# A change to a kernel

A Trainium2 kernel in Tile for eight cores. Each change is traced through the code before it is run; then its result is given, and at the end why.

## The inputs

From the reference program:

~~~python
kernel_name = 'mk_adaln_ffn_d1_seqx_r4_b1276e'
~~~

The reference program's inputs, by name, type and shape, before any split over the cores:

~~~text
x: bfloat16 [4, 512, 512]
fside_BxSxS_0: bfloat16 [4, 512, 512]
cond_512: bfloat16 [4, 128]
L0_cond_w: bfloat16 [512]
L0_cond_u: bfloat16 [512]
L0_ffn_gate_w: bfloat16 [32, 512]
L0_ffn_bias_corr: bfloat16 [32]
L0_ffn_up_w: bfloat16 [32, 256, 512]
L0_ffn_down_w: bfloat16 [32, 512, 256]
L0_ffn_shared_up_w: bfloat16 [1024, 512]
L0_ffn_shared_down_w: bfloat16 [512, 1024]
~~~

## The kernel

This version passes the check below. Lines that stand in the diff are not repeated here, as marked.

~~~python
import numpy as np
from concourse import mybir
import concourse.bass as bass
A = mybir.AluOpType
AF = mybir.ActivationFunctionType
BF = mybir.dt.bfloat16
F16 = mybir.dt.float16
F32 = mybir.dt.float32
I32 = mybir.dt.int32
ALL = [list(range(8))]
CORES = ("core_a", "core_b", "hbm")
E30 = float(np.exp(np.float32(30.0)))
LN_FLOOR = float(np.log(1e-8))
NT = 2048
DUMP = NT + 1
def input_shard_spec():
    return {
        "x": (("core_a", "core_b"), "hbm", None),
        "fside_BxSxS_0": (("core_a", "core_b"), None, None),
        "cond_512": (("core_a", "core_b"), None),
        "L0_ffn_up_w": (CORES, None, None),
        "L0_ffn_down_w": (CORES, None, None),
    }
def _consts():
    p = np.arange(128)
# ... lines 26 to 45 stand in the diff
    half[1, :, :256] = 255 - np.arange(256)
    half[1, :, 256] = 1
    half[0, :, 257] = 1
    return cb, ch, cf, half
def kernel(tc, ins, outs):
    nc = tc.nc
    out = outs[0]
    ins = {k: v[tuple(slice(None) for _ in v.shape)] for k, v in ins.items()}
    cb_np, ch_np, cf_np, half_np = _consts()
    cb_d = nc.inline_tensor(cb_np.astype(mybir.dt.np(BF)), name="cb")
    ch_d = nc.inline_tensor(ch_np.astype(np.float16), name="ch")
    cf_d = nc.inline_tensor(cf_np.astype(np.float32), name="cf")
    half_d = nc.inline_tensor(half_np.astype(np.float32), name="halfc")
    x, fs, cond = ins["x"], ins["fside_BxSxS_0"], ins["cond_512"]
    w_i, u_i = ins["L0_cond_w"], ins["L0_cond_u"]
    gate, bias = ins["L0_ffn_gate_w"], ins["L0_ffn_bias_corr"]
    up_w, dn_w = ins["L0_ffn_up_w"], ins["L0_ffn_down_w"]
    sup, sdn = ins["L0_ffn_shared_up_w"], ins["L0_ffn_shared_down_w"]
    PE, ACT, DVE, POOL = (
        mybir.EngineType.PE, mybir.EngineType.Activation, mybir.EngineType.DVE, mybir.EngineType.Pool,
    )
    with (
        tc.sbuf_pool(name="sb", bufs=1) as sb,
        tc.psum_pool(name="ps", bufs=1) as ps,
        tc.tile_pool(name="dr", bufs=1, space=bass.MemoryType.DRAM) as dr,
        tc.manual_schedule(engines={PE, ACT, DVE, POOL, mybir.EngineType.SP}),
    ):
        nc.scalar.preload_act_table_set("natural_log_exp_and_others")
        pid = nc.sync.partition_id()
        hsel = nc.sync.snap(pid % 2)
        fo = sb.tile([128, 2, 512], BF, name="fo")
        fm = sb.tile([128, 2, 512], BF, name="fm")
# ... lines 78 to 84 stand in the diff
        gw = sb.tile([32, 512], BF, name="gw")
        bias_b = sb.tile([128, 32], BF, name="bias_b")
        nc.scalar.dma_start(out=cond_b[:], in_=cond.to_broadcast([128, 128]))
        nc.scalar.dma_start(out=wu[0:4, :], in_=w_i.rearrange("(c p) -> c p", p=128))
        nc.scalar.dma_start(out=cb[:], in_=cb_d[:, :])
        nc.sync.dma_start(
            out=fo[:], in_=fs[0, bass.ds((1 - hsel) * 256, 256), :].rearrange("(a p) d -> p a d", p=128)
        )
        nc.sync.dma_start(out=hc[:], in_=half_d[bass.ds(hsel, 1), :, :].rearrange("o p f -> (o p) f"))
        nc.sync.dma_start(
            out=fm[:], in_=fs[0, bass.ds(hsel * 256, 256), :].rearrange("(a p) d -> p a d", p=128)
        )
        nc.sync.dma_start(out=xs[:], in_=x[0].rearrange("(a p) d -> p a d", p=128))
        nc.gpsimd.dma_start(out=wu[4:8, :], in_=u_i.rearrange("(c p) -> c p", p=128))
        nc.gpsimd.dma_start(out=gw[:], in_=gate[:, :])
        nc.gpsimd.dma_start(out=bias_b[:], in_=bias.unsqueeze(0).to_broadcast([128, 32]))
        ident, nlater, ones_b = cb[:, 0:128], cb[:, 128:256], cb[:, 256:384]
        sup_n = sb.tile([128, 8, 512], BF, name="sup_n")
        sdn_n = sb.tile([128, 4, 1024], BF, name="sdn_n")
        up_n = [sb.tile([128, 2, 512], BF, name=f"up_n{e}") for e in range(4)]
        dn_n = [sb.tile([128, 4, 256], BF, name=f"dn_n{e}") for e in range(4)]
        nc.sync.dma_start(out=sup_n[:], in_=sup[:, :].rearrange("(a p) d -> p a d", p=128))
        for e in range(4):
# ... lines 108 to 114 stand in the diff
        zer = sb.tile([128, 2, 512], BF, name="zer")
        wrm = sb.tile([128, 256], BF, name="wrm")
        nc.vector.memset(wrm[:], 0.0)
        w_ps = ps.tile([128, 256], F32, name="w_ps", tag="tr", bufs=2)
        for q in range(12):
            nc.tensor.matmul(w_ps[:], lhsT=wrm[:, 0:128], rhs=wrm[:], start=True, stop=True)
        nc.gpsimd.memset(zer[:], 0.0)
        for q in range(8):
            nc.sync.dma_start(
                out=part[1 + 256 * q : 257 + 256 * q, :].rearrange("(a p) d -> p a d", p=128), in_=zer[:]
            )
        nc.sync.dma_start(out=part[DUMP : DUMP + 256, :].rearrange("(a p) d -> p a d", p=128), in_=zer[:])
        nc.sync.dma_start(out=yd[DUMP : DUMP + 256, :].rearrange("(a p) d -> p a d", p=128), in_=zer[:])
        s0 = sb.tile([128, 4], F32, name="s0")
        tfv = sb.tile([128, 1], F32, name="tfv")
        mixv = sb.tile([128, 2], F32, name="mixv")
        lmix = sb.tile([128, 2], F32, name="lmix")
        ewc = sb.tile([128, 4], F32, name="ewc")
        ucol = sb.tile([128, 4], F32, name="ucol")
        lndc = sb.tile([128, 4], F32, name="lndc")
        dcol = sb.tile([128, 4], F32, name="dcol")
        nc.vector.reduce_sum(out=s0[:, 0:1], in_=cond_b[:], axis=mybir.AxisListType.X)
        nc.vector.tensor_scalar(out=s0[:, 1:2], in0=s0[:, 0:1], scalar1=-1.0, scalar2=80.0, op0=A.mult, op1=A.min)
        nc.scalar.activation(s0[:, 2:3], s0[:, 1:2], AF.Exp)
        wu_ps = ps.tile([128, 8], BF, name="wu_ps", tag="sm")
        nc.tensor.transpose(wu_ps[:], wu[:], ident[0:8, 0:8])
        nc.scalar.activation(ewc[:], wu_ps[:, 0:4], AF.Exp)
        nc.vector.tensor_scalar(out=s0[:, 3:4], in0=s0[:, 2:3], scalar1=1.0, scalar2=None, op0=A.add)
        nc.vector.reciprocal(tfv[:], s0[:, 3:4])
        nc.vector.tensor_scalar(out=mixv[:, 0:1], in0=tfv[:], scalar1=0.5, scalar2=0.5, op0=A.mult, op1=A.add)
        nc.vector.tensor_scalar(out=mixv[:, 1:2], in0=tfv[:], scalar1=0.2, scalar2=0.8, op0=A.mult, op1=A.add)
        nc.scalar.activation(lmix[:], mixv[:], AF.Ln)
        nc.vector.tensor_copy(out=ucol[:], in_=wu_ps[:, 4:8])
        nc.vector.tensor_scalar(out=lndc[:], in0=ewc[:], scalar1=-1.0, scalar2=lmix[:, 0:1], op0=A.mult, op1=A.add)
# ... lines 149 to 156 stand in the diff
        k_ps = ps.tile([128, 4, 256], BF, name="k_ps", tag="st", bufs=3)
        x_ps = ps.tile([128, 4, 256], BF, name="x_ps", tag="st", bufs=3)
        kmn = sb.tile([128, 2, 512], BF, name="kmn")
        xcl = sb.tile([128, 2, 512], BF, name="xcl")
        def flip(dst, src):
            for c in range(4):
                for a in range(2):
                    nc.tensor.transpose(
# ... lines 165 to 173 stand in the diff
        carF = sb.tile([128, 4, 2], F32, name="carF")
        fb = sb.tile([128, 2, 4, 2, 256], F32, name="fb", tag="b16b")
        fw, bw = fb[:, 0], fb[:, 1]
        src = sb.tile([128, 4, 2, 256], F32, name="src")
        own = sb.tile([128, 4, 2, 256], F32, name="own")
        work = sb.tile([128, 2, 4, 256], F32, name="work")
        lsg, eu = work[:, 0], work[:, 1]
        zz = sb.tile([128, 4, 256], F32, name="zz")
        y32 = sb.tile([128, 4, 256], F32, name="y32")
        y16 = sb.tile([128, 4, 256], BF, name="y16")
        kc = sb.tile([128, 4, 256], BF, name="kc")
        gT = sb.tile([128, 4, 32], F32, name="gT")
        def d_arg(c):
            nc.vector.scalar_tensor_tensor(arg[:, c, :], ko_ps[:, c, :], 30.0, jl[:, c, :], A.min, A.add)
            nc.scalar.activation(pw[:, c, :], arg[:, c, :], AF.Exp, accum_out=car[:, c, 1:2])
        def d_car(c0):
            for c in (c0, c0 + 1):
                nc.vector.scalar_tensor_tensor(
                    arg[:, c, :], pw[:, c, :], 1.0, ko_ps[:, c, :], A.mult, A.mult, accum_out=car[:, c, 0:1]
                )
            cs = slice(c0, c0 + 2)
            nc.vector.tensor_scalar(out=carF[:, cs], in0=car[:, cs], scalar1=hc[:, 256:257], scalar2=None, op0=A.mult)
            nc.vector.scalar_tensor_tensor(
                bw[:, cs, :, 255], car[:, cs], hc[:, 257:258], dcol[:, cs].unsqueeze(2).to_broadcast([128, 2, 2]),
                A.mult, A.mult,
            )
        def a_exp(c0):
            cs = slice(c0, c0 + 2)
            nc.scalar.activation(src[:, cs, 1, :], km_ps[:, cs, :], AF.Exp)
            nc.scalar.copy(kc[:, cs, :], k_ps[:, cs, :])
            for c in (c0, c0 + 1):
                nc.scalar.activation(eu[:, c, :], k_ps[:, c, :], AF.Exp, bias=ucol[:, c : c + 1])
        def a_lsg(c0):
            cs = slice(c0, c0 + 2)
            nc.scalar.activation(lsg[:, cs], x_ps[:, cs], AF.Exp, scale=-1.0)
# ... lines 209 to 217 stand in the diff
                A.mult, A.add,
            )
        def scan_b(c, n):
            nc.vector.tensor_tensor_scan(
                bw[:, c, n, 254::-1], src[:, c, n, 255:0:-1], dcol[:, c : c + 1].to_broadcast([128, 255]),
                bw[:, c, n, 255:256], A.add, A.mult,
            )
        sums = {}
# ... lines 226 to 233 stand in the diff
            nc.vector.scalar_tensor_tensor(zz[:, c, :], arg[:, c, :], LN_FLOOR, lsg[:, c, :], A.max, A.add)
            nc.scalar.activation(zz[:, c, :], zz[:, c, :], AF.Exp, scale=-1.0, bias=lmix[:, 1:2])
        def d_y(c):
            nc.vector.tensor_tensor(out=y32[:, c, :], in0=sums[c, 0][:], in1=zz[:, c, :], op=A.mult)
            for a in range(2):
                nc.tensor.matmul(
                    lg_ps[:, a, :], lhsT=y32[:, c, a * 128 : a * 128 + 128], rhs=gT[:, c, :],
                    start=(c == 0 and a == 0), stop=(c == 3 and a == 1), skip_group_check=True,
                )
            nc.scalar.copy(y16[:, c, :], y32[:, c, :])
        def y_flip(c):
            if c == 0:
                yst[0] = ps.tile([128, 2, 512], BF, name="y_ps", tag="st", bufs=3)
            for a in range(2):
                nc.tensor.transpose(
                    yst[0][:, a, c * 128 : c * 128 + 128], y16[:, c, a * 128 : a * 128 + 128], ident
                )
        supT = sb.tile([128, 4, 1024], BF, name="supT")
        sdnT = sb.tile([128, 8, 512], BF, name="sdnT")
        upT = [sb.tile([128, 4, 256], BF, name=f"upT{e}") for e in range(4)]
        dnT = [sb.tile([128, 2, 512], BF, name=f"dnT{e}") for e in range(4)]
        def evict(eng, dst, tp):
            if eng is nc.scalar:
                nc.scalar.copy(dst, tp)
            else:
                nc.vector.tensor_copy(out=dst, in_=tp)
        def w_sup(c, eng=nc.scalar):
            tp = ps.tile([128, 1024], BF, name="tp", tag="tr", bufs=2)
            for q in range(8):
                nc.tensor.transpose(tp[:, q * 128 : q * 128 + 128], sup_n[:, q, c * 128 : c * 128 + 128], ident)
            evict(eng, supT[:, c, :], tp[:])
        def w_sdn(q2, eng=nc.scalar):
            tp = ps.tile([128, 2, 512], BF, name="tp", tag="tr", bufs=2)
            for q in range(2):
                for c in range(4):
                    hq = 2 * q2 + q
                    nc.tensor.transpose(
                        tp[:, q, c * 128 : c * 128 + 128], sdn_n[:, c, hq * 128 : hq * 128 + 128], ident
                    )
            evict(eng, sdnT[:, 2 * q2 : 2 * q2 + 2, :], tp[:])
        def w_up(e, eng=nc.scalar):
            tp = ps.tile([128, 4, 256], BF, name="tp", tag="tr", bufs=2)
            for c in range(4):
                for h in range(2):
                    nc.tensor.transpose(
                        tp[:, c, h * 128 : h * 128 + 128], up_n[e][:, h, c * 128 : c * 128 + 128], ident
                    )
            evict(eng, upT[e][:], tp[:])
        def w_dn(e, eng=nc.scalar):
            tp = ps.tile([128, 2, 512], BF, name="tp", tag="tr", bufs=2)
            for h in range(2):
                for c in range(4):
                    nc.tensor.transpose(
                        tp[:, h, c * 128 : c * 128 + 128], dn_n[e][:, c, h * 128 : h * 128 + 128], ident
# ... lines 288 to 296 stand in the diff
        for c in range(4):
            nc.tensor.transpose(g_ps[:, c, :], gw[:, c * 128 : c * 128 + 128], ident[0:32, 0:32])
# ... lines 299 to 345 stand in the diff
        wsend = sb.tile([128, 8, 2, 4], F32, name="wsend")
        r1 = sb.tile([128, 2, 32], F32, name="r1")
        sc = sb.tile([128, 2, 32], F32, name="sc")
# ... lines 349 to 374 stand in the diff
        for a in range(2):
            nc.vector.max(mx[:, a, :], gs[:, a, :])
        nc.vector.tensor_tensor(out=gm[:], in0=gs[:], in1=mx[:, :, 3:4].to_broadcast([128, 2, 8]), op=A.is_ge)
        nc.vector.tensor_tensor(
            out=mk[:].rearrange("p a (g q) -> p (a g) q", q=4), in0=scc[:].rearrange("p a g q -> p (a g) q"),
            in1=gm[:].rearrange("p a g -> p (a g)").unsqueeze(2).to_broadcast([128, 16, 4]), op=A.mult,
        )
        nc.vector.tensor_tensor(
            out=mk[:], in0=mk[:], in1=cf[:, 0:32].unsqueeze(1).to_broadcast([128, 2, 32]), op=A.add
        )
        mx2 = sb.tile([128, 2, 8], F32, name="mx2")
        wt = sb.tile([128, 2, 32], F32, name="wt")
        wsum = sb.tile([128, 2], F32, name="wsum")
        for a in range(2):
            nc.vector.max(mx2[:, a, :], mk[:, a, :])
        for a in range(2):
            nc.vector.scalar_tensor_tensor(
                wt[:, a, :], mk[:, a, :], mx2[:, a, 3:4], sc[:, a, :], A.is_ge, A.mult, accum_out=wsum[:, a : a + 1]
            )
        nc.vector.tensor_scalar(out=wsum[:], in0=wsum[:], scalar1=1e-20, scalar2=None, op0=A.add)
        nc.vector.reciprocal(wsum[:], wsum[:])
        for a in range(2):
            nc.vector.tensor_scalar(
                out=wsend[:, :, a, :], in0=wt[:, a, :].rearrange("p (s e) -> p s e", e=4),
                scalar1=wsum[:, a : a + 1], scalar2=2.5, op0=A.mult, op1=A.mult,
            )
        ccx = tc.collective(replica_groups=ALL, shared_outs=[yd[:], wall[:]], sems=2)
        with ccx as cc:
            incy = 0
            nc.scalar.copy(ysend[:, 0, :], yst[0][:, 0, :])
            nc.scalar.copy(ysend[:, 1, :], yst[0][:, 1, :])
            incy += cc.remote_dma_broadcast_einops(
                ydv[:, :, 0, :], ysend[:, 0, :], remote_sem=cc.sems[0], repeat="R p d -> S p R d"
            )
            incw = cc.remote_dma_broadcast_einops(
                wall[:].rearrange("p r a e -> p r (a e)"), wsend[:].rearrange("p s a e -> p s (a e)"),
                remote_sem=cc.sems[1], rearrange="R p S f -> S p R f",
            )
            incy += cc.remote_dma_broadcast_einops(
                ydv[:, :, 1, :], ysend[:, 1, :], remote_sem=cc.sems[0], repeat="R p d -> S p R d"
            )
            cc.wait_inc(cc.sems[1], incw, acquire=[wall[:]])
            cc.wait_inc(cc.sems[0], incy, acquire=[yd[:]])
        hsh = sb.tile([128, 8, 256], BF, name="hsh")
        def s_up(q2):
            h_ps = ps.tile([128, 2, 256], F32, name="h_ps", tag="st", bufs=3)
            for q in range(2):
                hq = 2 * q2 + q
                for c in range(4):
                    nc.tensor.matmul(
                        h_ps[:, q, :], lhsT=supT[:, c, hq * 128 : hq * 128 + 128], rhs=y16[:, c, :],
                        start=(c == 0), stop=(c == 3),
                    )
# ... lines 428 to 442 stand in the diff
        pb = sb.tile([128, 4, 16], BF, name="pb")
        un = sb.tile([128, 4, 16], F32, name="un")
        nc.vector.tensor_scalar(out=mb[:], in0=wT, scalar1=0.0, scalar2=None, op0=A.is_gt)
# ... lines 446 to 455 stand in the diff
        nc.vector.tensor_tensor(out=posi[:].rearrange("p i e -> p e i"), in0=pos_ps[:], in1=un[:], op=A.add)
        pf = posi[:].rearrange("p i e -> p (i e)")
# ... lines 458 to 505 stand in the diff
        wsl = sb.tile([128, 8], F32, name="wsl")
# ... lines 507 to 515 stand in the diff
        def s_down(a):
            acc[a] = ps.tile([128, 512], F32, name=f"acc{a}", tag=f"acc{a}")
            for hq in range(8):
                nc.tensor.matmul(
                    acc[a][:], lhsT=hsh[:, hq, a * 128 : a * 128 + 128], rhs=sdnT[:, hq, :],
                    start=(hq == 0), stop=False,
# ... lines 522 to 559 stand in the diff
                        o_ps[:], lhsT=he[e][:, q, h * 128 : h * 128 + 128], rhs=dnT[e][:, q, :],
                        start=(q == 0), stop=(q == 1),
                    )
                ye = sb.tile([128, 512], BF, name="ye", bufs=8)
                nc.scalar.activation(ye[:], o_ps[:], AF.Copy, scale=wsl[:, j : j + 1])
                it = nc.gpsimd.indirect_dma_start(
                    out=part[:], out_offset=bass.IndirectOffsetOnAxis(ap=idx[:, j : j + 1], axis=0),
                    in_=ye[:], in_offset=None, compute_op=A.add,
                )
# ... lines 569 to 586 stand in the diff
        rcv = sb.tile([128, 2, 8, 512], BF, name="rcv", tag="b16b")
        pv = part[1 : NT + 1, :].rearrange("(s a p) d -> a p s d", s=8, a=2)
        fin = sb.tile([128, 2, 512], BF, name="fin")
        allf = sb.tile([128, 8, 2, 512], BF, name="allf")
        with tc.collective(replica_groups=ALL, shared_outs=[rcv[:], allf[:]], shared_ins=[], sems=4) as cc:
            for a in range(2):
                inc = cc.remote_dma_broadcast_einops(
# ... lines 594 to 604 stand in the diff
                    nc.tensor.matmul(acc[a][:], lhsT=ident, rhs=rcv[:, a, r, :], start=False, stop=(r == 7))
                nc.scalar.copy(fin[:, a, :], acc[a][:])
                inc = cc.remote_dma_broadcast_einops(
                    allf[:, :, a, :], fin[:, a, :], remote_sem=cc.sems[2 + a], repeat="R p d -> S p R d"
                )
                cc.wait_inc(cc.sems[2 + a], inc, acquire=[allf[:, :, a, :]])
        ov = out.rearrange("b (h a p) d -> a p (b h) d", h=2, a=2)
        for a in range(2):
            nc.sync.dma_start(out=ov[a], in_=allf[:, :, a, :])
~~~

## The check

Each version is built for the chip and then run in the instruction-level simulator with its race detector on. The run must end, and the outputs must be finite and agree with the reference within bounds. A version can fail by a data race, a semaphore race, a deadlock, NaN or inf, wrong values, a read of memory that it has not written, or a refusal by the build. The simulator fills memory that was never written with NaN and refuses most reads of bytes that still belong to an earlier tile. Tile gives a tile its slot at its first write; tiles of one tag take their slots in the order in which the code first writes them, while other ready work may be reordered; a deadlock over slots is found when the kernel is built.

## Change 1, to the kernel above

~~~diff
--- before.py
+++ after.py
@@ -26,20 +26,19 @@
     ident = np.eye(128)
     notlater = -(p[:, None] >= p[None, :]).astype(np.float64)
     cb = np.concatenate([ident, notlater, np.ones((128, 128))], 1)
-    iota = np.concatenate([np.arange(32), np.arange(8)])[None].repeat(128, 0)
-    tok = (np.arange(16)[None, :, None] * 128 + p[:, None, None] + 1).repeat(32, 2).reshape(128, 512)
+    hi = np.arange(32).repeat(4)[None].repeat(128, 0)
+    lo = np.arange(8).repeat(4)[None].repeat(128, 0)
+    tok = (np.arange(16)[None, :, None] * 128 + p[:, None, None] + 1).repeat(4, 2).reshape(128, 64)
     sel = np.zeros((128, 4, 128))
     for g in range(4):
-        for q in range(128):
-            sel[q, g, g * 32 + q % 32] = 1
-    blk = np.zeros((128, 2, 4, 8))
-    for q in range(128):
-        blk[q, :, q // 32, :] = 1
-    ch = np.concatenate([iota, tok, sel.reshape(128, 512), blk.reshape(128, 64)], 1)
+        sel[p, g, g * 32 + p // 4] = 1
+    blk = np.zeros((128, 16, 4))
+    blk[p, :, p % 4] = 1
+    ch = np.concatenate([hi, lo, sel.reshape(128, 512), blk.reshape(128, 64), tok], 1)
     tiny = -(np.arange(32) + 1) * 1e-30
     reset = np.ones((4, 16))
     reset[:, 0] = 0
-    dump = DUMP + p[:, None] + 128 * (np.arange(8) % 2)[None, :]
+    dump = DUMP + p[:, None] + 128 * (np.arange(8) // 4)[None, :]
     cf = np.concatenate([tiny[None].repeat(128, 0), reset.reshape(1, 64).repeat(128, 0), dump], 1)
     half = np.zeros((2, 128, 258))
     half[0, :, :256] = np.arange(256)
@@ -78,7 +77,8 @@
         xs = sb.tile([128, 2, 512], BF, name="xs")
         hc = sb.tile([128, 258], F32, name="hc")
         cb = sb.tile([128, 384], BF, name="cb_s")
-        ch = sb.tile([128, 1128], F16, name="ch_s")
+        ch = sb.tile([128, 736], F16, name="ch_s")
+        val = sb.tile([128, 2, 64], F16, name="val")
         cf = sb.tile([128, 104], F32, name="cf_s")
         cond_b = sb.tile([128, 128], BF, name="cond_b")
         wu = sb.tile([8, 128], BF, name="wu")
@@ -108,7 +108,8 @@
             nc.sync.dma_start(out=up_n[e][:], in_=up_w[e].rearrange("(a p) d -> p a d", p=128))
             nc.sync.dma_start(out=dn_n[e][:], in_=dn_w[e].rearrange("(a p) d -> p a d", p=128))
         nc.sync.dma_start(out=cf[:], in_=cf_d[:, :])
-        nc.sync.dma_start(out=ch[:], in_=ch_d[:, :])
+        nc.sync.dma_start(out=ch[:], in_=ch_d[:, 0:736])
+        nc.sync.dma_start(out=val[:, 0, :], in_=ch_d[:, 736:800])
         nc.sync.dma_start(out=sdn_n[:], in_=sdn[:, :].rearrange("(a p) d -> p a d", p=128))
         yd = dr.tile([NT + 1 + 256, 512], BF, name="yd")
         part = dr.tile([NT + 1 + 256, 512], BF, name="part")
@@ -149,8 +150,10 @@
         nc.vector.tensor_scalar(out=lndc[:], in0=lndc[:], scalar1=-1e4, scalar2=None, op0=A.max)
         nc.scalar.activation(dcol[:], lndc[:], AF.Exp)
         jl = sb.tile([128, 4, 256], F32, name="jl")
-        for c in range(2):
-            nc.gpsimd.tensor_scalar(out=jl[:, c, :], in0=hc[:, 0:256], scalar1=lndc[:, c : c + 1], scalar2=None, op0=A.mult)
+        def d_jl(c, eng):
+            eng.tensor_scalar(out=jl[:, c, :], in0=hc[:, 0:256], scalar1=lndc[:, c : c + 1], scalar2=None, op0=A.mult)
+        d_jl(0, nc.vector)
+        d_jl(1, nc.vector)
         idf = sb.tile([128, 128], F32, name="idf")
         ko_ps = ps.tile([128, 4, 256], BF, name="ko_ps", tag="tr", bufs=2)
         km_ps = ps.tile([128, 4, 256], BF, name="km_ps", tag="st", bufs=3)
@@ -165,9 +168,6 @@
                         dst[:, c, a * 128 : a * 128 + 128], src[:, a, c * 128 : c * 128 + 128], ident
                     )
         flip(ko_ps, fo)
-        nc.vector.tensor_scalar(out=kmn[:], in0=fm[:], scalar1=30.0, scalar2=None, op0=A.min)
-        flip(km_ps, kmn)
-        flip(k_ps, fm)
         arg = sb.tile([128, 4, 256], F32, name="arg")
         pw = sb.tile([128, 4, 256], F32, name="pw")
         car = sb.tile([128, 4, 2], F32, name="car")
@@ -209,9 +209,12 @@
             nc.scalar.activation(lsg[:, cs], lsg[:, cs], AF.Ln, bias=1.0)
         def p_src(c):
             nc.gpsimd.tensor_tensor(out=src[:, c, 0, :], in0=src[:, c, 1, :], in1=kc[:, c, :], op=A.mult)
+        def p_eu(c):
+            nc.gpsimd.tensor_scalar(out=eu[:, c, :], in0=eu[:, c, :], scalar1=E30, scalar2=None, op0=A.min)
         def p_own(c):
-            nc.gpsimd.tensor_scalar(out=own[:, c, 1, :], in0=eu[:, c, :], scalar1=E30, scalar2=None, op0=A.min)
-            nc.gpsimd.tensor_tensor(out=own[:, c, 0, :], in0=own[:, c, 1, :], in1=kc[:, c, :], op=A.mult)
+            nc.gpsimd.tensor_tensor(out=own[:, c, 0, :], in0=eu[:, c, :], in1=kc[:, c, :], op=A.mult)
+        def p_add(c):
+            nc.gpsimd.tensor_tensor(out=own[:, c, 1, :], in0=eu[:, c, :], in1=fw[:, c, 1, :], op=A.add)
         def scan_f(c, n):
             nc.vector.tensor_tensor_scan(
                 fw[:, c, n, :], dcol[:, c : c + 1].to_broadcast([128, 256]), src[:, c, n, :], carF[:, c, n : n + 1],
@@ -226,8 +229,9 @@
         def add_up(c, n):
             t = ps.tile([128, 256], F32, name=f"sum{n}", tag=f"acc{n}")
             sums[c, n] = t
-            for q, part_ in enumerate((own, fw, bw)):
-                nc.tensor.matmul(t[:], lhsT=idf[:], rhs=part_[:, c, n, :], start=(q == 0), stop=(q == 2))
+            terms = (own, bw) if n else (own, fw, bw)
+            for q, term in enumerate(terms):
+                nc.tensor.matmul(t[:], lhsT=idf[:], rhs=term[:, c, n, :], start=(q == 0), stop=(q == len(terms) - 1))
         lg_ps = ps.tile([128, 2, 32], F32, name="lg_ps", tag="sm")
         yst = {}
         def d_zz(c):
@@ -288,9 +292,13 @@
                     )
             evict(eng, dnT[e][:], tp[:])
         d_arg(0)
+        nc.vector.tensor_scalar(out=kmn[:], in0=fm[:], scalar1=30.0, scalar2=None, op0=A.min)
+        flip(km_ps, kmn)
+        flip(k_ps, fm)
         d_arg(1)
-        for c in range(2, 4):
-            nc.gpsimd.tensor_scalar(out=jl[:, c, :], in0=hc[:, 0:256], scalar1=lndc[:, c : c + 1], scalar2=None, op0=A.mult)
+        d_jl(2, nc.gpsimd)
+        d_jl(3, nc.gpsimd)
+        nc.gpsimd.tensor_copy(out=idf[:], in_=ident)
         nc.vector.tensor_scalar(out=xcl[:], in0=xs[:], scalar1=-80.0, scalar2=None, op0=A.max)
         flip(x_ps, xcl)
         g_ps = ps.tile([128, 4, 32], BF, name="g_ps", tag="tr", bufs=2)
@@ -299,47 +307,45 @@
         d_car(0)
         a_exp(0)
         p_src(0)
-        p_src(1)
-        nc.gpsimd.tensor_copy(out=idf[:], in_=ident)
-        p_own(0)
-        p_own(1)
+        p_eu(0)
         scan_f(0, 1)
         scan_b(0, 1)
+        p_add(0)
+        p_own(0)
+        p_src(1)
+        p_eu(1)
         d_arg(2)
         d_arg(3)
         a_lsg(0)
         nc.scalar.copy(gT[:], g_ps[:])
         a_exp(2)
-        p_src(2)
-        p_src(3)
-        p_own(2)
-        p_own(3)
+        add_up(0, 1)
         scan_f(0, 0)
         scan_b(0, 0)
-        for c in range(4):
+        nc.scalar.activation(arg[:, 0, :], sums[0, 1][:], AF.Ln)
+        add_up(0, 0)
+        d_car(2)
+        a_lsg(2)
+        for c in range(1, 4):
+            scan_f(c, 1)
+            p_add(c)
+            p_own(c)
+            if c < 3:
+                p_src(c + 1)
+                p_eu(c + 1)
+            scan_b(c, 1)
+            d_zz(c - 1)
             add_up(c, 1)
             nc.scalar.activation(arg[:, c, :], sums[c, 1][:], AF.Ln)
-            if c == 0:
-                add_up(0, 0)
-                d_car(2)
-                d_zz(0)
-            else:
-                scan_f(c, 0)
-                d_zz(c)
-                scan_b(c, 0)
-                add_up(c, 0)
-            if c == 0:
-                a_lsg(2)
-            if c < 3:
-                scan_f(c + 1, 1)
-                d_y(c)
-                scan_b(c + 1, 1)
-                y_flip(c)
-                if c >= 1:
-                    w_sup(c - 1)
-            else:
-                d_y(c)
-                y_flip(c)
+            scan_f(c, 0)
+            d_y(c - 1)
+            scan_b(c, 0)
+            y_flip(c - 1)
+            w_sup(c - 1)
+            add_up(c, 0)
+        d_zz(3)
+        d_y(3)
+        y_flip(3)
         ysend = sb.tile([128, 2, 512], BF, name="ysend")
         ydv = yd[1 : NT + 1, :].rearrange("(r a p) d -> p r a d", r=8, a=2)
         wall = sb.tile([128, 8, 2, 4], F32, name="wall")
@@ -349,26 +355,23 @@
         scc = sb.tile([128, 2, 8, 4], F32, name="scc")
         nc.vector.tensor_scalar(out=r1[:], in0=lg_ps[:], scalar1=-1.0, scalar2=80.0, op0=A.mult, op1=A.min)
         nc.scalar.activation(r1[:], r1[:], AF.Exp)
-        nc.vector.tensor_scalar(out=r1[:], in0=r1[:], scalar1=1.0, scalar2=None, op0=A.add)
-        nc.vector.reciprocal(sc[:], r1[:])
+        nc.scalar.activation(r1[:], r1[:], AF.Ln, bias=1.0)
+        nc.scalar.activation(sc[:], r1[:], AF.Exp, scale=-1.0)
         nc.vector.tensor_tensor(
             out=scc[:].rearrange("p a g q -> p a (g q)"), in0=sc[:],
             in1=bias_b[:].unsqueeze(1).to_broadcast([128, 2, 32]), op=A.add,
         )
         hi = sb.tile([128, 16, 2], F32, name="hi")
-        lo = sb.tile([128, 16, 2], F32, name="lo")
+        pr = sb.tile([128, 16, 2], F32, name="pr")
+        g1 = sb.tile([128, 16], F32, name="g1")
+        g2 = sb.tile([128, 16], F32, name="g2")
+        gs = sb.tile([128, 2, 8], F32, name="gs")
         sv = scc[:].rearrange("p a g (h z) -> p (a g) h z", z=2)
         nc.vector.tensor_tensor(out=hi[:], in0=sv[:, :, :, 0], in1=sv[:, :, :, 1], op=A.max)
-        nc.vector.tensor_tensor(out=lo[:], in0=sv[:, :, :, 0], in1=sv[:, :, :, 1], op=A.min)
-        g1 = sb.tile([128, 16], F32, name="g1")
-        g2 = sb.tile([128, 16], F32, name="g2")
-        g3 = sb.tile([128, 16], F32, name="g3")
-        gs = sb.tile([128, 2, 8], F32, name="gs")
-        nc.vector.tensor_tensor(out=g1[:], in0=hi[:, :, 0], in1=hi[:, :, 1], op=A.max)
-        nc.vector.tensor_tensor(out=g2[:], in0=hi[:, :, 0], in1=hi[:, :, 1], op=A.min)
-        nc.vector.tensor_tensor(out=g3[:], in0=lo[:, :, 0], in1=lo[:, :, 1], op=A.max)
-        nc.vector.tensor_tensor(out=g2[:], in0=g2[:], in1=g3[:], op=A.max)
-        nc.vector.tensor_tensor(out=gs[:].rearrange("p a g -> p (a g)"), in0=g1[:], in1=g2[:], op=A.add)
+        nc.vector.tensor_tensor(out=pr[:], in0=sv[:, :, :, 0], in1=sv[:, :, :, 1], op=A.add)
+        nc.vector.tensor_tensor(out=g1[:], in0=hi[:, :, 0], in1=hi[:, :, 1], op=A.add)
+        nc.vector.tensor_tensor(out=g2[:], in0=pr[:, :, 0], in1=pr[:, :, 1], op=A.max)
+        nc.vector.tensor_tensor(out=gs[:].rearrange("p a g -> p (a g)"), in0=g1[:], in1=g2[:], op=A.max)
         mx = sb.tile([128, 2, 8], F32, name="mx")
         gm = sb.tile([128, 2, 8], F32, name="gm")
         mk = sb.tile([128, 2, 32], F32, name="mk")
@@ -428,15 +431,11 @@
             hr = sb.tile([128, 2, 256], BF, name="hr", bufs=2)
             nc.scalar.activation(hr[:], h_ps[:], AF.Relu)
             nc.gpsimd.tensor_tensor(out=hsh[:, 2 * q2 : 2 * q2 + 2, :], in0=hr[:], in1=hr[:], op=A.mult)
-        w_sup(2)
         w_sup(3)
-        w_up(0, nc.vector)
+        w_up(0)
         w_dn(0, nc.vector)
+        w_up(1, nc.vector)
         s_up(0)
-        s_up(1)
-        s_up(2)
-        s_up(3)
-        w_up(1)
         wv = wall[:].rearrange("p r a e -> p (r a) e")
         wT = wall[:].rearrange("p r a e -> p e (r a)")
         mb = sb.tile([128, 4, 16], BF, name="mb")
@@ -446,10 +445,15 @@
         nc.vector.tensor_tensor_scan(
             pb[:].rearrange("p e i -> p (e i)"), cf[:, 32:96], mb[:].rearrange("p e i -> p (e i)"), 0.0, A.mult, A.add
         )
+        nc.gpsimd.tensor_copy(out=val[:, 1, :], in_=wv.rearrange("p i e -> p (i e)"))
         nc.vector.tensor_scalar(out=un[:], in0=wT, scalar1=0.0, scalar2=1024.0, op0=A.is_le, op1=A.mult)
         pos_ps = ps.tile([128, 4, 16], F32, name="pos_ps", tag="sm")
         nc.tensor.matmul(pos_ps[:], lhsT=nlater, rhs=mb[:], start=True, stop=False)
         nc.tensor.matmul(pos_ps[:], lhsT=ones_b, rhs=pb[:], start=False, stop=True)
+        s_up(1)
+        s_up(2)
+        w_dn(1)
+        w_up(2)
         posi = sb.tile([128, 16, 4], I32, name="posi")
         ab = sb.tile([128, 2, 64], I32, name="ab")
         ah = sb.tile([128, 2, 64], F16, name="ah")
@@ -458,48 +462,45 @@
         nc.vector.tensor_scalar(out=ab[:, 1, :], in0=pf, scalar1=7, scalar2=None, op0=A.bitwise_and)
         nc.vector.tensor_scalar(out=ab[:, 0, :], in0=pf, scalar1=3, scalar2=None, op0=A.arith_shift_right)
         nc.vector.tensor_copy(out=ah[:], in_=ab[:])
-        oa = sb.tile([128, 64, 32], F16, name="oa")
-        ob = sb.tile([128, 64, 8], F16, name="ob")
-        rb = sb.tile([128, 16, 2, 32], F16, name="rb")
-        w16 = sb.tile([128, 64], F16, name="w16")
-        nc.gpsimd.tensor_copy(out=w16[:], in_=wv.rearrange("p i e -> p (i e)"))
+        oa = sb.tile([128, 16, 32, 4], F16, name="oa")
+        ob = sb.tile([128, 16, 8, 4], F16, name="ob")
+        rb = sb.tile([128, 2, 16, 8, 4], F16, name="rb")
         nc.vector.tensor_tensor(
-            out=ob[:], in0=ah[:, 1, :].unsqueeze(2).to_broadcast([128, 64, 8]),
-            in1=ch[:, 32:40].unsqueeze(1).to_broadcast([128, 64, 8]), op=A.is_equal,
-        )
-        nc.gpsimd.tensor_tensor(
-            out=rb[:, :, 0, :], in0=ob[:].rearrange("p (i e) b -> p i (e b)", i=16),
-            in1=ch[:, 40:552].rearrange("p (i f) -> p i f", i=16), op=A.mult,
-        )
+            out=ob[:], in0=ah[:, 1, :].rearrange("p (i e) -> p i e", e=4).unsqueeze(2).to_broadcast([128, 16, 8, 4]),
+            in1=ch[:, 128:160].rearrange("p (b e) -> p b e", e=4).unsqueeze(1).to_broadcast([128, 16, 8, 4]),
+            op=A.is_equal,
+        )
+        for s in range(2):
+            nc.vector.tensor_tensor(
+                out=rb[:, s], in0=ob[:],
+                in1=val[:, s, :].rearrange("p (i e) -> p i e", e=4).unsqueeze(2).to_broadcast([128, 16, 8, 4]),
+                op=A.mult,
+            )
         for q in range(2):
-            sl = slice(32 * q, 32 * q + 32)
+            sl = slice(8 * q, 8 * q + 8)
             nc.vector.tensor_tensor(
-                out=oa[:, sl, :], in0=ah[:, 0, sl].unsqueeze(2).to_broadcast([128, 32, 32]),
-                in1=ch[:, 0:32].unsqueeze(1).to_broadcast([128, 32, 32]), op=A.is_equal,
-            )
-        for i2 in range(2):
-            isl = slice(8 * i2, 8 * i2 + 8)
-            nc.vector.tensor_tensor(
-                out=rb[:, isl, 1, :].rearrange("p i (e b) -> p i e b", e=4),
-                in0=ob[:].rearrange("p (i e) b -> p i e b", i=16)[:, isl],
-                in1=w16[:].rearrange("p (i e) -> p i e", i=16)[:, isl].unsqueeze(3).to_broadcast([128, 8, 4, 8]),
-                op=A.mult,
-            )
+                out=oa[:, sl],
+                in0=ah[:, 0, 32 * q : 32 * q + 32].rearrange("p (i e) -> p i e", e=4).unsqueeze(2).to_broadcast([128, 8, 32, 4]),
+                in1=ch[:, 0:128].rearrange("p (a e) -> p a e", e=4).unsqueeze(1).to_broadcast([128, 8, 32, 4]),
+                op=A.is_equal,
+            )
+        s_up(3)
+        w_dn(2)
         t_ps = ps.tile([128, 64], F32, name="t_ps", tag="sm")
         for i in range(16):
             nc.tensor.matmul(
-                t_ps[:], lhsT=oa[:, 4 * i : 4 * i + 4, :].rearrange("p e a -> p (e a)"),
-                rhs=rb[:, i].rearrange("p s f -> p (s f)"), start=(i == 0), stop=(i == 15),
-            )
-        tm = sb.tile([128, 2, 4, 2, 4], F16, name="tm")
+                t_ps[:], lhsT=oa[:, i].rearrange("p a e -> p (a e)"), rhs=rb[:, :, i].rearrange("p s b e -> p s (b e)"),
+                start=(i == 0), stop=(i == 15),
+            )
+        tm = sb.tile([128, 2, 2, 4, 4], F16, name="tm")
         nc.vector.tensor_tensor(
-            out=tm[:].rearrange("p s e h l -> p (s e h l)"), in0=t_ps[:], in1=ch[:, 1064:1128], op=A.mult
+            out=tm[:].rearrange("p s h l e -> p (s h l e)"), in0=t_ps[:], in1=ch[:, 672:736], op=A.mult
         )
         i_ps = ps.tile([128, 16], F32, name="i_ps", tag="sm")
         for g in range(4):
             nc.tensor.matmul(
-                i_ps[:], lhsT=ch[:, 552 + 128 * g : 680 + 128 * g],
-                rhs=tm[:, :, :, :, g].rearrange("p s e h -> p (s e) h"), start=(g == 0), stop=(g == 3),
+                i_ps[:], lhsT=ch[:, 160 + 128 * g : 288 + 128 * g],
+                rhs=tm[:, :, :, g, :].rearrange("p s h e -> p (s h) e"), start=(g == 0), stop=(g == 3),
             )
         emp = sb.tile([128, 8], F32, name="emp")
         idx = sb.tile([128, 8], I32, name="idx")
@@ -507,9 +508,6 @@
         nc.vector.scalar_tensor_tensor(emp[:], i_ps[:, 0:8], 0.0, cf[:, 96:104], A.is_equal, A.mult)
         nc.vector.tensor_tensor(out=idx[:], in0=i_ps[:, 0:8], in1=emp[:], op=A.add)
         nc.vector.tensor_copy(out=wsl[:], in_=i_ps[:, 8:16])
-        w_dn(1)
-        w_up(2)
-        w_dn(2)
         w_up(3)
         w_dn(3)
         acc = {}
@@ -522,38 +520,40 @@
                 )
             nc.tensor.matmul(acc[a][:], lhsT=ident, rhs=xs[:, a, :], start=False, stop=False)
         xe = {}
-        for j in range(8):
+        for j in (0, 4, 1, 5, 2, 6, 3, 7):
             xe[j] = sb.tile([128, 512], BF, name="xe", bufs=8)
             nc.gpsimd.indirect_dma_start(
                 out=xe[j][:], out_offset=None, in_=yd[:],
                 in_offset=bass.IndirectOffsetOnAxis(ap=idx[:, j : j + 1], axis=0),
             )
-        he = {}
+        he, xeT = {}, {}
         prev = []
-        def e_up(e):
+        SYNC = mybir.DependencyInfo(mybir.DependencyClass.Sync, mybir.DependencyReason.DATA)
+        def e_flip(e):
             xt_ps = ps.tile([128, 4, 256], BF, name="xt_ps", tag="tr", bufs=2)
-            xeT = sb.tile([128, 4, 256], BF, name="xeT", bufs=2)
+            xeT[e] = sb.tile([128, 4, 256], BF, name="xeT", bufs=2)
             for h in range(2):
                 for c in range(4):
                     nc.tensor.transpose(
-                        xt_ps[:, c, h * 128 : h * 128 + 128], xe[2 * e + h][:, c * 128 : c * 128 + 128], ident
-                    )
-            nc.vector.tensor_copy(out=xeT[:], in_=xt_ps[:])
-            h_ps = ps.tile([128, 2, 256], F32, name="h_ps", tag="st", bufs=3)
+                        xt_ps[:, c, h * 128 : h * 128 + 128], xe[e + 4 * h][:, c * 128 : c * 128 + 128], ident
+                    )
+            nc.vector.tensor_copy(out=xeT[e][:], in_=xt_ps[:])
+        def e_up(e):
             he[e] = sb.tile([128, 2, 256], BF, name="he", bufs=2)
+            hr = sb.tile([128, 2, 256], BF, name="hr", bufs=2)
             for h in range(2):
+                h_ps = ps.tile([128, 256], F32, name="h_ps", tag="st", bufs=3)
                 for c in range(4):
                     nc.tensor.matmul(
-                        h_ps[:, h, :], lhsT=upT[e][:, c, h * 128 : h * 128 + 128], rhs=xeT[:, c, :],
+                        h_ps[:], lhsT=upT[e][:, c, h * 128 : h * 128 + 128], rhs=xeT[e][:, c, :],
                         start=(c == 0), stop=(c == 3),
                     )
-            hr = sb.tile([128, 2, 256], BF, name="hr", bufs=2)
-            nc.scalar.activation(hr[:], h_ps[:], AF.Relu)
-            nc.vector.tensor_tensor(out=he[e][:], in0=hr[:], in1=hr[:], op=A.mult)
+                nc.scalar.activation(hr[:, h, :], h_ps[:], AF.Relu)
+                nc.vector.tensor_tensor(out=he[e][:, h, :], in0=hr[:, h, :], in1=hr[:, h, :], op=A.mult)
         def e_down(e):
             insts = []
             for h in range(2):
-                j = 2 * e + h
+                j = e + 4 * h
                 o_ps = ps.tile([128, 512], F32, name="o_ps", tag="st", bufs=3)
                 for q in range(2):
                     nc.tensor.matmul(
@@ -569,18 +569,24 @@
                 insts.append(it.ins)
             tc.declare_no_dep(insts[1], insts[0], reason="disjoint rows")
             for it in insts:
-                for pv_ in prev:
-                    tc.add_manual_dep(
-                        it, pv_.name, mybir.DependencyInfo(mybir.DependencyClass.Sync, mybir.DependencyReason.DATA),
-                        reason="sums of two experts",
-                    )
+                for before in prev:
+                    tc.add_manual_dep(it, before.name, SYNC, reason="sums of two experts")
             prev[:] = insts
+        e_flip(0)
         e_up(0)
-        for e in range(1, 4):
-            e_up(e)
-            e_down(e - 1)
+        e_flip(1)
+        e_down(0)
+        e_up(1)
+        e_flip(2)
+        e_down(1)
+        e_up(2)
+        e_flip(3)
+        e_down(2)
+        e_up(3)
+        for q2 in range(2):
+            w_sdn(q2)
         e_down(3)
-        for q2 in range(4):
+        for q2 in range(2, 4):
             w_sdn(q2)
         s_down(0)
         s_down(1)
@@ -594,11 +600,7 @@
                     rcv[:, a], pv[a], remote_sem=cc.sems[a], rearrange="R p S d -> S p R d"
                 )
                 for pv_ in prev:
-                    tc.add_manual_dep(
-                        cc.last_trigger.ins, pv_.name,
-                        mybir.DependencyInfo(mybir.DependencyClass.Sync, mybir.DependencyReason.DATA),
-                        reason="last sums",
-                    )
+                    tc.add_manual_dep(cc.last_trigger.ins, pv_.name, SYNC, reason="last sums")
                 cc.wait_inc(cc.sems[a], inc, acquire=[rcv[:, a]])
             for a in range(2):
                 for r in range(8):
~~~

### Trace

1. Hunks in order.
 - `_consts`: `ch` becomes hi (0:128), lo (128:160), sel (160:672), blk (672:736), tok (736:800); the dump rows become `// 4`.
 - New tile `val` [128,2,64] F16; `ch` shrinks to 736 columns; two DMAs split the constant.
 - `d_jl` moves jl 0 and 1 to Vector. kmn and the km/k flips move after `d_arg(0)` (tag "st"). `idf` copy moves earlier.
 - `p_eu`, `p_own`, `p_add` replace the old own chain; `add_up` for n=1 uses two terms.
 - The scan loop is rotated (tags acc0, acc1, sm, st, tr).
 - The sigmoid uses Ln and Exp; the group top-2 uses `pr`.
 - Weight flips and `s_up` calls are reordered. Index building takes layout (a e)/(b e), with tile j = e + 4h.
 - `e_up` is split into `e_flip` and `e_up` with one `h_ps` per h; calls are reordered, and manual dependencies share `SYNC`.

2. Constants. `hi` is 32·4 = 128 wide, `lo` 8·4 = 32, sel 512, blk 64: 736, and tok 64 ends at 800. `ch_d[:, 0:736]` and `ch_d[:, 736:800]` match both tiles. The reads `ch[:, 0:128]`, `128:160`, `160+128g : 288+128g` (last 544:672) and `672:736` hit the right parts. tok reaches 15·128+127+1 = 2048, exact in fp16. SBUF falls: ch loses 784 bytes per partition, val adds 256, and w16 goes.

3. Is the slot map consistent? `oa[:, i]` flattens to (a e), so a row of `t_ps` is m = 4a+e. `rb[:, :, i]` gives columns (s, b, e'), 2·8·4 = 64. Cross terms e≠e' exist; `blk[p, :, p % 4]` keeps e' = p%4. Then `sel` sends row p to partition g·32 + p//4, with g the l part of b = 4h+l. `tm[:, :, :, g, :]` has columns s, h, e, so column 8s+4h+e. First case g=0: a=0, e=0 goes to partition 0. Last case g=3: a=31 goes to partition 127. `i_ps[:, 0:8]` are token numbers at j = 4h+e and 8:16 are weights. `e_flip` uses `xe[e + 4 * h]` and `e_down` uses `j = e + 4 * h`: the same mapping.

4. Can an unselected token match? `un` adds 1024, so the high part is 128 or about that, outside 0..31, and the equality is false. Each selected token whose position is below 256 hits one (a,e) for each expert e that it is routed to; from 256 on its high part is 32 or more and matches none. Empty slots give 0, and `emp` adds DUMP+p+128h. For h=1 the last row is 2049+127+128 = 2304, inside 2305 rows.

5. `declare_no_dep(insts[1], insts[0])`: do the two halves share rows? The halves of expert e hold different slots, hence different tokens, and the dump rows differ by 128 through `arange(8) // 4`, which agrees with j//4. Across experts, the `prev` loop orders both adds after both earlier ones with a Sync edge. The Trainium skill's DMA page requires just such a wait for accumulating DMAs on the same bytes. The last trigger still waits for expert 3. No race here.

6. Operands of the index stage. `ob`, `rb[:, s]` and `oa[:, sl]` have a partition dim and three free dims, [16,8,4] or [8,32,4]; the removed code ran tensor_tensor on [8,4,8] with a broadcast too. All lie in SBUF. `val[:, 0, :]` comes by DMA; `val[:, 1, :]` by `nc.gpsimd.tensor_copy` from `wv` after the acquire of wall; both precede the products in code. Matmul rhs `p s (b e)` is 64 elements against t_ps 64; `(s h) e` is 16 against i_ps 16, and the s,h merge is legal because stride 32 = 2·16.

7. Backward/forward sums. `p_eu(c)` clamps eu in place, then `p_add(c)` writes own[c,1] = eu + fw[c,1], and `p_own(c)` writes own[c,0] = eu·kc. For n=1 the terms are own and bw: the same three addends. For c=0 `p_add(0)` follows `scan_f(0,1)`; for c=1 and c=3 it follows the scan in the same trip. `p_src(1)`, `p_src(2)`, `p_src(3)` stand before `scan_f(c,0)` of their trips, and `a_exp(2)` stands before the loop. Every read has a writer before it. GpSimd touches no PSUM in any of them.

8. Does Ln into `arg` clash? `arg[:, 0]` is overwritten after `d_car(0)`; arg[2] and arg[3] after `d_car(2)`, which stands before the loop. `d_zz(c-1)` in trip c reads arg written in the previous trip (or before the loop for c=1), and `a_lsg(2)` precedes `d_zz(2)`. `d_zz(3)`, `d_y(3)`, `y_flip(3)` follow the loop, so channels 0..3 each appear once, in order, keeping start at c=0 and stop at c=3 of lg_ps.

9. Slots of acc0/acc1, one each. `add_up(1,1)` needs sums[0,1] freed by the Ln before the loop. `add_up(c,0)` needs sums[c-1,0] freed by `d_y(c-1)`, earlier in the same trip. Trip 3 ends with sums[3,0] read by `d_y(3)`; `acc[0]` follows. No reader stands after its successor's first write.

10. Slots "st" (three): km, k, x, then y_ps in trip 1. km is last read by `a_exp(2)`, before. h_ps of `s_up(0)` takes k's, also free. Then `ysend` frees y_ps before the s_up calls. In the experts each h_ps is read by its Relu at once and o_ps by its Copy. "tr" (two): w_ps, ko, g, then tp of `w_sup(0)`, which needs ko or g free; the copy of `g_ps` into `gT` and `d_car(2)` both precede the loop. "sm": wu, lg, pos, t, i, each read before the next write. No slot cycle.

11. Ring tiles: he[2] needs `e_down(0)`, called before `e_up(2)`; xeT[2] needs `e_up(0)`, before `e_flip(2)`; hr is consumed per half. Reordered flips: w_sup 0,1,2,3; w_up 0,1,2,3; w_dn 0,1,2,3; w_sdn 0..3; s_up 0..3, each once and before its consumer.

12. Router numbers. For logits of moderate size r1 and Ln(1+r1) are finite and Exp(-Ln(1+r1)) is positive and finite, so `is_gt 0` still holds. Both functions sit in the preloaded natural_log_exp set, which the Trainium skill's ScalarE page lists as holding both. The top-2 sum of four is max(h0+h1, pair0, pair1): if the top two share a pair, pr has them, else the two maxima do. Rounding could move a near tie; nothing printed makes that likely.

13. Forecast: no fault found. The riskiest new access is the undeclared-order pair of accumulating scatters under the new j numbering, closed by `128 * (np.arange(8) // 4)` with `j = e + 4 * h`. What remains is routing sensitivity to the Ln/Exp sigmoid.

Verdict before the run: it passes the check (chance of passing: 85 in 100).

### Result

The version passed the check.

## Why change 1 passed

A near version was refused by the build:

~~~text
AssertionError: scalar_tensor_tensor: in0 and in1 cannot both be in PSUM; an instruction reads at most one non-scalar input from PSUM (copy one to SBUF first)
~~~

From that version to this one:

~~~diff
--- before.py
+++ after.py
@@ -541,12 +541,14 @@
         def e_up(e):
             he[e] = sb.tile([128, 2, 256], BF, name="he", bufs=2)
-            h_ps = ps.tile([128, 2, 256], F32, name="h_ps", tag="st", bufs=3)
+            hr = sb.tile([128, 2, 256], BF, name="hr", bufs=2)
             for h in range(2):
+                h_ps = ps.tile([128, 256], F32, name="h_ps", tag="st", bufs=3)
                 for c in range(4):
                     nc.tensor.matmul(
-                        h_ps[:, h, :], lhsT=upT[e][:, c, h * 128 : h * 128 + 128], rhs=xeT[e][:, c, :],
+                        h_ps[:], lhsT=upT[e][:, c, h * 128 : h * 128 + 128], rhs=xeT[e][:, c, :],
                         start=(c == 0), stop=(c == 3),
                     )
-            nc.vector.scalar_tensor_tensor(he[e][:], h_ps[:], 0.0, h_ps[:], A.max, A.mult)
+                nc.scalar.activation(hr[:, h, :], h_ps[:], AF.Relu)
+                nc.vector.tensor_tensor(out=he[e][:, h, :], in0=hr[:, h, :], in1=hr[:, h, :], op=A.mult)
         def e_down(e):
             insts = []
~~~

The rule is stated by the message and by the Trainium skill's PSUM page. A VectorE instruction takes at most one tensor input from PSUM. The page adds that with two, trn2 reads the second as zeros and reports no error.

The place most easily broken is the squared ReLU in `e_up`. The near version had `nc.vector.scalar_tensor_tensor(he[e][:], h_ps[:], 0.0, h_ps[:], A.max, A.mult)`. There in0 and in1 are both `h_ps`, a tile of `ps`, and the build refused exactly that. The message names the instruction and both operands, and this line alone fits among those that differ.

The passing version splits the work. `nc.scalar.activation(hr[:, h, :], h_ps[:], AF.Relu)` makes ScalarE the only reader of `h_ps` and writes `hr`, a tile of `sb`. Then `nc.vector.tensor_tensor(out=he[e][:, h, :], in0=hr[:, h, :], in1=hr[:, h, :], op=A.mult)` reads only SBUF. The kernel before the change had the same Relu-then-multiply pair over both halves at once, so the change only cuts it per `h`.

By the page, the refused form on a chip would multiply by zeros; not run. The split of `h_ps` per half is in the near diff too, but the message does not concern it.

The trace in hindsight. The forecast was right. The operand rule that separates the two versions was never tested. Step 10 comes nearest, with "each h_ps is read by its Relu at once", but uses it only for slots; step 6 checks operand memory only for the index stage. Step 13 names the scatter pair as the riskiest access, while the near version failed in `e_up`. Recounted and right: 1128 − 736 = 392 columns, 784 bytes; 2049 + 127 + 128 = 2304, the last of 2305 rows. Step 12's remark on near ties is a guess about the inputs; the pass settles it for those inputs, as it does the new slot map and the rotated scan loop, in the simulator only.

To carry over. When an elementwise step on a matmul result is fused or split, check each Vector instruction's tensor inputs: at most one may lie in PSUM, and using the same PSUM tile twice counts as two.
